# A change to a kernel

A Trainium2 kernel in raw Bass. Each change is traced through the code before it is run; then its result is given, and at the end why.

## The inputs

From the reference program:

~~~python
kernel_name = 'mk_adaln_d2_jaxref_r4_4881b5'
~~~

The reference program's inputs, by name, type and shape:

~~~text
L0_attn_query: float32 [4, 1024, 256]
L0_attn_Wq: float32 [256, 256]
L0_attn_bq: float32 [256]
L0_attn_Wk: float32 [256, 256]
L0_attn_bk: float32 [256]
L0_attn_Wv: float32 [256, 256]
L0_attn_bv: float32 [256]
L0_attn_Wo: float32 [256, 256]
L0_attn_bo: float32 [256]
L0_attn_conv_w: float32 [16, 16, 3]
L0_attn_conv_b: float32 [16]
L0_ffn_W_fc: float32 [1024, 256]
L0_ffn_W_proj: float32 [256, 1024]
L0_c: float32 [4, 256]
L0_wmod: float32 [256, 1536]
L1_attn_Wq: float32 [256, 256]
L1_attn_bq: float32 [256]
L1_attn_Wk: float32 [256, 256]
L1_attn_bk: float32 [256]
L1_attn_Wv: float32 [256, 256]
L1_attn_bv: float32 [256]
L1_attn_Wu: float32 [256, 256]
L1_attn_bu: float32 [256]
L1_attn_Wo: float32 [256, 256]
L1_attn_bo: float32 [256]
L1_attn_scale: float32 [256]
L1_ffn_Wg: float32 [256, 8]
L1_ffn_W1: float32 [8, 256, 512]
L1_ffn_W2: float32 [8, 256, 512]
L1_ffn_W3: float32 [8, 512, 256]
L1_c: float32 [4, 256]
L1_wmod: float32 [256, 1536]
~~~

## The kernel

This version passes the check below. Parts that the changes do not touch are left out, as marked.

~~~python
from contextlib import ExitStack
import numpy as np
import concourse.bass as bass
from concourse import mybir
ALU = mybir.AluOpType
ACT = mybir.ActivationFunctionType
AX = mybir.AxisListType.X
F32 = mybir.dt.float32
F32R = mybir.dt.float32r
F16 = mybir.dt.float16
BF16 = mybir.dt.bfloat16
U32 = mybir.dt.uint32
I32 = mybir.dt.int32
P = 128
# ... lines 15 to 17 left out
        for _ in range(steps):
# ... lines 19 to 33 left out
def adaln_two_layer_kernel(nc, query, Wq0, bq0, Wk0, bk0, Wv0, bv0, Wo0, bo0, conv_w, conv_b, W_fc, W_proj, c0, wmod0,
                           Wq1, bq1, Wk1, bk1, Wv1, bv1, Wu1, bu1, Wo1, bo1, scale1, Wg, W1, W2, W3, c1, wmod1, out):
    B, S, E = query.shape
    H0, _, KS = conv_w.shape
    D0 = E // H0
    H1, D1 = 8, E // 8
    F = W_fc.shape[0]
    NX, _, HID = W1.shape
    T = S // P
    C = E // P
    FC = F // P
    HC = HID // P
    G = 2
    TG = T // G
    N = S // G
    TILES = H0 * T
    NK = H0 - 1
    NMOD = 6 * E
# ... lines 52 to 75 left out
    with ExitStack() as ctx:
        def sb(name, shape, dt=F32):
            return ctx.enter_context(nc.sbuf_tensor(name, shape, dt))
        def sem(name):
            return ctx.enter_context(nc.semaphore(name))
        ident = sb("ident", [P, P])
# ... lines 82 to 92 left out
        WfcT = sb("WfcT", [P, C, F])
        WprojT = sb("WprojT", [P, FC, E])
        Wg_sb = sb("Wg_sb", [P, C, NX])
        bq_col = sb("bq_col", [P, C])
        bk_col = sb("bk_col", [P, C])
        bv_row = sb("bv_row", [P, E])
        bo0_row = sb("bo0_row", [P, E])
        bqkvu_row = sb("bqkvu_row", [P, 4 * E])
        bo1_row = sb("bo1_row", [P, E])
        scale_row = sb("scale_row", [P, E])
        filt = sb("filt", [P, C, H0, KS])
        filt_h = [sb(f"filt_h{i}", [P, C, KS]) for i in range(2)]
        convb_row = sb("convb_row", [P, H0])
        siluT = sb("siluT", [P, 2, C, B])
        X = sb("X", [P, T, E])
# ... lines 108 to 118 stand in the diff
        rstd = sb("rstd", [P, T])
        V_head = [sb(f"V_head{i}", [P, T, VW], BF16) for i in range(2)]
        exp_bias = sb("exp_bias", [P, 2])
        neg_max = sb("neg_max", [P, 2])
        row_inv = sb("row_inv", [P, T, H0])
        KV = [sb(f"KV{i}", [P, C, P]) for i in range(2)]
        kv_new = sb("kv_new", [P, C, P])
        V_rest = kv_new[:, 0, :].rearrange("p (t d) -> p t d", d=D0)
# ... lines 127 to 133 left out
        before = sb("before", [P, P], BF16)
# ... lines 135 to 142 left out
        KB = 256
# ... lines 144 to 146 left out
        arena = sb("arena", [P, 64 * KB])
        def at(kib, *shape, space=work):
            n = int(np.prod(shape))
            flat = space[:, int(kib * KB):int(kib * KB) + n]
            if len(shape) == 1:
                return flat
            if len(shape) == 2:
                return flat.rearrange("p (a b) -> p a b", b=shape[1])
            if len(shape) == 3:
                return flat.rearrange("p (a b c) -> p a b c", b=shape[1], c=shape[2])
# ... lines 157 to 168 stand in the diff
        P_both = [p.bitcast(F16) for p in P_buf]
        PT_both = [at(48 + 4 * i, S, space=arena).bitcast(F16).rearrange("p (t q) -> p t q", q=P) for i in range(RINGP)]
        P_hi = [p[:, 0:2 * KB].bitcast(F16) for p in P_buf]
        P_lo = [p[:, 2 * KB:4 * KB].bitcast(F16) for p in P_buf]
        PT_buf = [at(48 + 4 * i, S, space=arena) for i in range(RINGP)]
# ... lines 174 to 179 left out
        Q_hi = at(0, C, S, space=split)
        Q_lo = at(8, C, S, space=split)
        Kt_hi = [at(16 + 8 * i, C, S, space=split) for i in range(2)]
        Kt_lo = [at(32 + 8 * i, C, S, space=split) for i in range(2)]
        Kt = [Hn[:, :, :].rearrange("p (c a) e -> p c (a e)", c=C), hT[:, :, :]]
        hid = at(0, FC, GT)
# ... lines 186 to 237 left out
        XF = [Hn[:, :, :], hT[:, :, :].rearrange("p c (a e) -> p (c a) e", e=E), at(44, T, E), X[:, :, :]]
        gb_rows = MOD[:, 0, 0:B, :]
        score_c = ctx.enter_context(nc.psum_tensor("score_c", [P, 1024], F32))
        pv_banks = [ctx.enter_context(nc.psum_tensor(f"pv_bank{i}", [P, 512], F32)) for i in range(2)]
        bank = [score_c[:, 0:512], score_c[:, 512:1024], pv_banks[0][:, :], pv_banks[1][:, :]]
        score_a = ctx.enter_context(nc.psum_tensor("score_a", [P, 1024], F32))
        score_b = ctx.enter_context(nc.psum_tensor("score_b", [P, 1024], F32))
        scores = [score_a, score_b, score_c]
        wide = [score_a[:, 0:512], score_a[:, 512:1024], score_b[:, 0:512], score_b[:, 512:1024]]
        first_ps = [bank[0], bank[1], wide[0], wide[1]]
        qkv_ps = [bank[0], bank[1]] + wide
        pv_tiles = [b.rearrange("p (k n) -> p k n", n=64)[:, 0:2, 0:VW] for b in bank[2:4]]
        s_ident = sem("s_ident")
# ... lines 251 to 256 stand in the diff
        s_silu_ps = sem("s_silu_ps")
        s_silu_sb = sem("s_silu_sb")
        s_modps = sem("s_modps")
        s_modcp = sem("s_modcp")
        s_modrow = sem("s_modrow")
        s_modst = sem("s_modst")
        s_const = sem("s_const")
        s_moda = sem("s_moda")
# ... lines 265 to 267 left out
        s_h0 = sem("s_h0")
        s_hT0_ps = sem("s_hT0_ps")
        s_hT0 = sem("s_hT0")
        s_x = sem("s_x")
# ... lines 272 to 282 left out
        s_vhead = sem("s_vhead")
# ... lines 284 to 356 left out
        s_yo = sem("s_yo")
        s_ys = [sem(f"s_ys{s}") for s in range(2)]
# ... lines 359 to 365 stand in the diff
                          (Wo1, WoT1, None)]
        wt_banks = []
        for i, (_, dst, slot) in enumerate(square_weights):
            blocks = [stage_sq[i][:, oc, ic * P:(ic + 1) * P] for ic in range(C) for oc in range(C)]
            wt_banks.append((blocks, dst[:, :, :] if slot is None else dst[:, :, slot * E:(slot + 1) * E]))
        for ic in range(C):
            for half in range(2):
                blocks = [stage_fc[:, 4 * half + k, ic * P:(ic + 1) * P] for k in range(4)]
                wt_banks.append((blocks, WfcT[:, ic:ic + 1, half * 512:(half + 1) * 512]))
        for pair in range(FC // 2):
            blocks = [stage_proj[:, oc, f * P:(f + 1) * P] for f in (2 * pair, 2 * pair + 1) for oc in range(C)]
            wt_banks.append((blocks, WprojT[:, 2 * pair:2 * pair + 2, :]))
        x_dram = query.rearrange("b (t p) e -> b p t e", p=P)
# ... lines 379 to 381 left out
        def group_rows(dram, n):
            return dram[n // G, :, n % G * TG:(n % G + 1) * TG, :]
        a_dram = heads_dram.rearrange("b (t p) e -> b p t e", p=P)
        res_dram = resid_dram.rearrange("b (t p) e -> b p t e", p=P)
# ... lines 386 to 393 stand in the diff
            def load_batch(b, g):
                tiles = slice(g * TG, (g + 1) * TG)
                sp.dma_start(X[:, tiles, :], x_dram[b, :, tiles, :]).then_inc(s_x, 16)
            def load_mod(b):
                for l in range(2):
                    sp.dma_start(MODV[b % 2][:, l, :, :], mod_rows_dram[l, b, :].rearrange(
                        "(m e) -> m e", e=E).partition_broadcast(P)).then_inc(s_md[b % 2], 16)
            def transpose_probs(t):
# ... lines 402 to 404 left out
                    sp.wait_ge(s_pv, t - RINGP + 1)
                sp.dma_start_transpose(PT_both[r], P_both[r]).then_inc(s_pt[r], 16)
# ... lines 407 to 413 stand in the diff
                    transpose_probs(t)
                sp.wait_ge(s_att, (b + 1) * T)
# ... lines 416 to 418 left out
            def load_rows(n):
                sp.dma_start(XB[n % 4], group_rows(x_dram, n)).then_inc(s_xb[n % 4], 16)
            def middle(n):
# ... lines 422 to 425 left out
                if 0 <= done < NG:
                    sp.wait_ge(s_h[3], done + 1)
                    sp.dma_start(group_rows(res_dram, done), XB[done % 4]).then_inc(s_xres, 16)
                    if done % 2 == 1 and done // G + 2 < B:
                        load_mod(done // G + 2)
# ... lines 431 to 460 left out
                block_out_weights(k, s, e, wait)
            sp.wait_ge(s_modrow, 1)
# ... lines 463 to 472 stand in the diff
            for b in range(B):
                attention_batch(b)
            sp.wait_ge(s_h0, 2 * (B + 1))
# ... lines 476 to 492 left out
            for b in range(B):
                sp.dma_start(gb_rows[:, b, :],
                             mod_rows_dram[1, b, 5 * E:6 * E].partition_broadcast(P)).then_inc(s_fin_in, 16)
# ... lines 496 to 503 left out
            for b in range(B):
                for g in range(G):
                    tiles = slice(g * TG, (g + 1) * TG)
                    sp.wait_ge(s_fin, b * T + (g + 1) * TG)
                    sp.dma_start(out_dram[b, :, tiles, :], XF[b][:, tiles, :]).then_inc(s_out, 16)
# ... lines 509 to 518 stand in the diff
            nc.gpsimd.drain()
            nc.gpsimd.affine_select(out=ident[:, :], in_=ident[:, :], compare_op=ALU.not_equal, fill=1.0, base=0,
                                    pattern=[[-1, P]], channel_multiplier=1)
            nc.gpsimd.affine_select(out=causal[:, :], in_=causal[:, :], compare_op=ALU.is_ge, fill=0.0, base=0,
# ... lines 523 to 527 left out
            nc.gpsimd.memset(every[:, :], 1.0)
            nc.gpsimd.tensor_tensor(before[:, :], causal[:, :], ident[:, :], ALU.subtract)
            nc.gpsimd.drain()
# ... lines 531 to 536 stand in the diff
                for c in range(C):
                    pool.wait_ge(s_ktap, b * (NK * C) + (h - 1) * C + c + 1)
                    tick(0)
                    for t in (2, 1):
# ... lines 541 to 546 left out
                        last = nc.gpsimd.tensor_tensor(Kt[i][:, c, :], Kt[i][:, c, :],
                                                       tap_mid if t == 1 and c == 0 else tap, ALU.add)
# ... lines 549 to 551 left out
            def split_keys(b, h, i):
                for c in range(C):
                    pool.wait_ge(s_kt_hi, b * (H0 * C) + h * C + c + 1)
                    nc.gpsimd.tensor_tensor(Kt_lo[i][:, c, :], Kt[i][:, c, :], Kt_hi[i][:, c, :].bitcast(F32),
                                            ALU.subtract).then_inc(s_kt_lo, 1)
            def split_v(b, h, i):
# ... lines 558 to 564 left out
                nc.gpsimd.tensor_tensor(part[2], V_rest, part[1], ALU.subtract).then_inc(s_vhead, 1)
# ... lines 566 to 586 left out
            for n in range(NG + 2):
                if n < NG:
                    for j in range(TG):
                        pool.wait_ge(s_p1sb, n * 2 * TG + 2 * j + 2)
                        nc.gpsimd.tensor_tensor(T1[:, j, :], T1[:, j, :], bqkvu_row[:, :], ALU.add).then_inc(s_t1, 1)
# ... lines 592 to 638 left out
        def _(pe):
            mm = nc.tensor.matmul
            pe.wait_ge(s_ident, 1)
            pe.wait_ge(s_silu_c, 1)
            for l in range(2):
                for c in range(C):
                    k = l * C + c
# ... lines 646 to 652 stand in the diff
                    pe.wait_ge(s_modcp, 3)
                for n in range(3):
                    for c in range(C):
                        last = mm(wide[n + 1][0:B, :], siluT[:, l, c, :],
# ... lines 657 to 668 stand in the diff
                    for j in range(TG):
                        last = nc.tensor.transpose(first_ps[2 * g + c][:, j * P:(j + 1) * P],
                                                   h0[:, g * TG + j, c * P:(c + 1) * P], ident[:, :])
                    last.then_inc(s_hT0_ps, 1)
            def project_qkv(b, units):
                for u in units:
# ... lines 675 to 678 left out
                    dst = qkv_ps[u % 6]
                    if u < 8:
                        w, oc, g = (WkT0, WqT0)[u // 4], u % 2, (u % 4) // 2
                        for c in range(C):
                            last = mm(dst, w[:, c, oc * P:(oc + 1) * P], hT[:, c, g * N:(g + 1) * N],
                                      start=(c == 0), stop=(c == C - 1))
                    else:
                        for k in range(2):
                            j = 2 * (u - 8) + k
                            for c in range(C):
                                last = mm(dst[:, k * E:(k + 1) * E], hT[:, c, j * P:(j + 1) * P], WvT0[:, c, :],
                                          start=(c == 0), stop=(c == C - 1))
                    last.then_inc(s_qkv_ps, 1)
            def score_tile(b, h, hs, qt):
                i, lt = hs % 2, hs * T + qt
                if qt == 0:
                    pe.wait_ge(s_kt_lo, b * (H0 * C) + h * C + C)
# ... lines 696 to 705 left out
            def times_v(b, h, hs, qt):
                i, lt, r = hs % 2, hs * T + qt, qt % RINGP
                t = b * TILES + h * T + qt
                if qt == 0:
                    pe.wait_ge(s_vhead, b * H0 + h + 1)
# ... lines 711 to 753 left out
            def heads_out(n):
                pe.wait_ge(s_al[n % 2], 16 * (n // 2 + 1))
                if n >= 2:
                    pe.wait_ge(s_at[1], (n - 1) * TG)
                    pe.wait_ge(s_kv, kv_count((n - 1) * TG - 1 - n % G))
# ... lines 759 to 762 left out
            def ffn_in(n):
                pe.wait_ge(s_hT[1], n * C + C)
                for f in range(FC):
# ... lines 766 to 770 left out
                    else:
                        pe.wait_ge(s_relu, n * FC + f - 3)
# ... lines 773 to 776 left out
            def ffn_out(n):
                pe.wait_ge(s_hid, (n + 1) * FC)
# ... lines 779 to 795 left out
            def linear_a(n, j):
# ... lines 797 to 800 left out
                elif n + 1 < NG:
                    pe.wait_ge(s_relu, (n + 2) * FC)
# ... lines 803 to 878 left out
            def ranks(b):
                pe.wait_ge(s_onehot, b + 1)
                pe.wait_ge(s_spk, min(2 * (b * G + 4), 2 * NG))
# ... lines 882 to 977 left out
            with pe.Fori(0, B) as b:
# ... lines 979 to 988 left out
                for h in range(H0 - 2, H0):
                    attention_head(b, h, h)
                project_qkv(b + 1, range(4))
                for qt in range(T - LAG, T):
                    times_v(b, H0 - 1, H0 - 1, qt)
# ... lines 994 to 996 left out
            experts()
        @block.scalar
# ... lines 999 to 1027 stand in the diff
                nc.scalar.drain()
                nc.scalar.activation(std[:, 0:TG], ln_var[:, 0:TG], ACT.Exp, scale=-0.5).then_inc(s_std[k], 1)
            def features(n, k, dst):
                for c in range(C):
                    act.wait_ge(s_hT_ps[k], n * C + c + 1)
                    copy(dst[:, c, :], bank[c][:, :]).then_inc(s_hT[k], 1)
# ... lines 1034 to 1038 left out
            def first_features(seen, g):
                for c in range(C):
                    act.wait_ge(s_hT0_ps, seen + g * C + c + 1)
                    copy(hT[:, c, g * N:(g + 1) * N], first_ps[2 * g + c]).then_inc(s_hT0, 1)
            def keys_hi(b, h, i, c):
                copy(Kt_hi[i][:, c, :], Kt[i][:, c, :]).then_inc(s_kt_hi, 1)
            def filter_head(h, i):
                copy(filt_h[i][:, :, :], filt[:, :, bass.ds(h, 1), :].rearrange("p c h t -> p c (h t)"))
            def first_tap(h, i, c):
                nc.scalar.activation(Kt[i][:, c, :], K_raw[:, c, 0:S], ACT.Copy,
                                     scale=filt[:, c, bass.ds(h, 1), 0]).then_inc(s_ktap, 1)
            def middle_tap(h):
                nc.scalar.activation(tap_mid, K_raw[:, 0, 1:1 + S], ACT.Copy,
                                     scale=filt[:, 0, bass.ds(h, 1), 1]).then_inc(s_mid, 1)
# ... lines 1053 to 1083 left out
            def project_out(n, layer):
                for j in range(TG):
# ... lines 1086 to 1088 left out
                    copy(AT[layer][j % 2].rearrange("p a b -> p (a b)"), bank[j % 2][:, 0:E]).then_inc(s_at[layer], 1)
            def ffn_in(n):
                for f in range(FC + 1):
                    k = n * FC + f
                    if f < FC:
# ... lines 1094 to 1096 left out
                        nc.scalar.activation(relu[f % 2], wide[(f + 2) % 4], ACT.Relu).then_inc(s_relu, 1)
# ... lines 1098 to 1104 left out
            def project1(n):
                for u in range(2 * TG):
# ... lines 1107 to 1111 left out
                    copy(T1[:, j, half * 512:(half + 1) * 512], bank[u % 2][:, :]).then_inc(s_p1sb, 1)
# ... lines 1113 to 1121 left out
            def silus(n, j):
                nc.scalar.activation(T1[:, j, 2 * E:4 * E], T1[:, j, 2 * E:4 * E], ACT.Silu).then_inc(s_silu1, 1)
            def copy_qk(n, j):
# ... lines 1125 to 1129 left out
                copy(kT[t % 3].rearrange("p a b -> p (a b)"), wide[t % 2][:, E:2 * E]).then_inc(s_qkT, 1)
# ... lines 1131 to 1149 left out
            def logits(n):
                features(n, 3, hT3)
                act.wait_ge(s_logit, n + 1)
                copy(gate[0][:, n % G * TG:(n % G + 1) * TG, :],
                     bank[2][:, 0:TG * NX].rearrange("p (t x) -> p t x", x=NX)).then_inc(s_logit_sb, 1)
            def middle(n):
# ... lines 1156 to 1182 left out
                if n >= 2 and n % 2 == 1:
                    act.wait_ge(s_gap, (n - 2) // G + 1)
                    nc.scalar.activation(top[:, 3, :], top[:, 2, :], ACT.Exp).then_inc(s_gexp, 1)
            def rows_hi(k, s):
                act.wait_ge(s_xt, k + 1)
                copy(x_hi[s].rearrange("p c n -> p (c n)"), bank[0][:, :]).then_inc(s_x_hi, 1)
            def weights_hi(s, i, seen):
                act.wait_ge(s_w12[s], seen)
                copy(W12_hi[s][:, C * i:C * i + C, :], W12s[s][:, C * i:C * i + C, :]).then_inc(s_w12_hi, 1)
            def out_weights_hi(s, seen):
                act.wait_ge(s_w3[s], seen)
                copy(W3_hi[s], W3s[s]).then_inc(s_w3_hi, 1)
            def hidden(k, hc, between, reused):
                n = HC * k + hc
                act.wait_ge(s_hx, n + 1)
                nc.scalar.activation(silu[hc % 2], wide[hc][:, 0:BLK], ACT.Silu).then_inc(s_silux, 1)
# ... lines 1199 to 1202 left out
                copy(G_hi[hc], wide[hc][:, 0:BLK]).then_inc(s_g_hi, 1)
# ... lines 1204 to 1226 left out
            def weigh_first(n):
                act.wait_ge(s_yg[n % RING], 16 * TOP * (n // RING + 1))
                if n >= 2:
# ... lines 1230 to 1237 stand in the diff
                for u in range(8):
                    oc, g = u % 2, (u % 4) // 2
                    act.wait_ge(s_qkv_ps, b * 12 + u + 1)
                    if u < 4:
                        dst, bias = K_raw[:, oc, 1 + g * N:1 + (g + 1) * N], bk_col
                    else:
                        dst, bias = QT[:, oc, g * N:(g + 1) * N], bq_col
                    nc.scalar.activation(dst, qkv_ps[u % 6], ACT.Identity, bias=bias[:, oc:oc + 1]).then_inc(s_qk_act, 1)
                nc.scalar.drain()
                for c in range(C):
                    copy(Q_hi[:, c, :], QT[:, c, :]).then_inc(s_q_hi, 1)
# ... lines 1249 to 1263 left out
                for h in range(H0 - 2, H0):
# ... lines 1265 to 1271 left out
        def _(dve):
            V_ = nc.vector
            for k in range(NBK):
                V_.memset(count[:, k:k + 1], float(k))
            for x in range(NX):
                V_.memset(region[:, x:x + 1], float(x * REGION))
                V_.memset(free_row[:, x:x + 1], float(x * REGION))
            V_.memset(blockdiag[:, :], 0.0)
            for x in range(NX):
                V_.memset(rank_bonus[:, x:x + 1], float(NX - x))
# ... lines 1282 to 1309 stand in the diff
                sq = square_y[:, 0:n]
                V_.scalar_tensor_tensor(out=sq, in0=guess, scalar=-0.5, in1=guess, op0=ALU.mult, op1=ALU.mult)
                V_.drain()
                V_.scalar_tensor_tensor(out=sq, in0=v, scalar=eps, in1=sq, op0=ALU.add, op1=ALU.mult)
                V_.drain()
                V_.scalar_tensor_tensor(out=root, in0=sq, scalar=1.5, in1=guess, op0=ALU.add, op1=ALU.mult)
                V_.drain()
            def norm(n, k, dst):
                l, m, mod, x = k // 2, 3 * (k % 2), MODV[n // G % 2], XB[n % 4]
# ... lines 1319 to 1328 left out
                if k == 3 and n >= 4:
                    dve.wait_ge(s_scat, TOP * T * 16 * (n // G - 1))
                for j in range(TG):
                    V_.scalar_tensor_tensor(out=dst[:, j, :], in0=x[:, j, :], scalar=mv[:, j, 0:1],
# ... lines 1333 to 1335 left out
                for j in range(TG):
                    last = V_.scalar_tensor_tensor(out=dst[:, j, :], in0=dst[:, j, :], scalar=rstd[:, j:j + 1],
                                                   in1=mod[:, l, m, :], op0=ALU.mult, op1=ALU.add)
                last.then_inc(s_h[k], 1)
                V_.drain()
            def first_centre(b, j):
                return V_.scalar_tensor_tensor(out=h0[:, j, :], in0=X[:, j, :], scalar=mv[:, j, 0:1],
                                               in1=MODA[:, bass.ds(b, 1), 1, :].rearrange("p a e -> p (a e)"),
                                               op0=ALU.subtract, op1=ALU.mult)
            def first_scale(b, j):
                return V_.scalar_tensor_tensor(out=h0[:, j, :], in0=h0[:, j, :], scalar=rstd[:, j:j + 1],
                                               in1=MODA[:, bass.ds(b, 1), 0, :].rearrange("p a e -> p (a e)"),
# ... lines 1348 to 1354 stand in the diff
                V_.drain()
# ... lines 1356 to 1364 stand in the diff
                    last = first_scale(0, j)
                    if j % TG == TG - 1:
                        last.then_inc(s_h0, 1)
            def convolve_first_head(b):
                dve.wait_ge(s_qk_act, b * 8 + 4)
                for c in range(C):
                    V_.tensor_scalar(Kt[0][:, c, :], K_raw[:, c, 0:S], filt[:, c, 0, 0:1], None, ALU.mult)
                for t in (1, 2):
                    V_.drain()
                    for c in range(C):
                        last = V_.scalar_tensor_tensor(out=Kt[0][:, c, :], in0=K_raw[:, c, t:t + S],
                                                       scalar=filt[:, c, 0, t:t + 1], in1=Kt[0][:, c, :],
                                                       op0=ALU.mult, op1=ALU.add)
                        if t == 2:
                            last.then_inc(s_k0, 1)
            def largest(b, h, hs, qt):
# ... lines 1381 to 1384 left out
                V_.scalar_tensor_tensor(out=exp_bias[:, i:i + 1], in0=neg_max[:, i:i + 1],
                                        scalar=convb_row[:, bass.ds(h, 1)], in1=convb_row[:, bass.ds(h, 1)],
                                        op0=ALU.subtract, op1=ALU.add).then_inc(s_max, 1)
# ... lines 1388 to 1394 left out
            def sums(b, h, qt, whole):
                dve.wait_ge(s_pv, b * TILES + h * T + qt + 2)
                pv = pv_tiles[qt // 2 % 2]
                V_.reduce_sum(A[:, qt:qt + 2, bass.ds(h * D0, D0)],
                              pv[:, :, 1:VW].rearrange("p k (v d) -> p k d v", v=VP), AX)
                V_.reciprocal(row_inv[:, qt:qt + 2, bass.ds(h, 1)], pv[:, :, 0:1]).then_inc(s_sums, 1)
                if whole:
                    V_.drain()
                    for k in range(qt, qt + 2):
                        heads = A[:, k, :].rearrange("p (h d) -> p h d", d=D0)
                        V_.tensor_tensor(heads, heads, row_inv[:, k, :].unsqueeze(2).to_broadcast([P, H0, D0]),
# ... lines 1406 to 1412 stand in the diff
                elif qt < 6:
                    if qt == 2:
# ... lines 1415 to 1418 left out
                    if qt % 2 == 1:
                        last.then_inc(s_h0, 1)
            def attention_head(b, h, hs):
                next_stats, last_head = hs == H0 - 2, hs == H0 - 1
                for qt in range(T):
                    if next_stats:
                        if qt == 0:
                            dve.wait_ge(s_x, b * 32 + 64)
                        V_.bn_stats(stats[:, qt, :], X[:, qt, :])
# ... lines 1428 to 1445 left out
            def project_out(n, layer, dsts, bias):
                for i in range(2):
                    part = XB[n % 4][:, 2 * i:2 * i + 2, :]
                    dve.wait_ge(s_op[layer], n * TG + 2 * i + 2)
                    V_.tensor_tensor(prod, dsts[i].rearrange("p (k e) -> p k e", k=2),
                                     bias[:, :].unsqueeze(1).to_broadcast([P, 2, E]),
                                     ALU.add).then_inc(s_op_used[layer], 1)
# ... lines 1453 to 1457 left out
            def heads_out(n):
                dve.wait_ge(s_xb[n % 4], 16 * (n // 4 + 1))
                dve.wait_ge(s_md[n // G % 2], 32 * (n // G // 2 + 1))
# ... lines 1461 to 1487 left out
            def activate1(n):
# ... lines 1489 to 1492 left out
                for j in range(TG):
                    V_.scalar_tensor_tensor(out=T1[:, j, 0:2 * E], in0=T1[:, j, 0:2 * E], scalar=0.0, in1=EX[:, j, :],
                                            op0=ALU.max, op1=ALU.add).then_inc(s_elu, 1)
# ... lines 1496 to 1507 left out
            def sum_key_values(n, j):
# ... lines 1509 to 1518 left out
                if t % T >= 1:
                    V_.tensor_tensor(kv_new[:, :, :], ps, diag, ALU.mult)
                    V_.drain()
                    V_.tensor_tensor(KV[(t + 1) % 2][:, :, :], KV[t % 2][:, :, :], kv_new[:, :, :],
                                     ALU.add).then_inc(s_kv, 1)
                else:
                    V_.tensor_tensor(KV[(t + 1) % 2][:, :, :], ps, diag, ALU.mult).then_inc(s_kv, 1)
                V_.drain()
            def mask(n, j):
                t = n * TG + j
                for c in range(C):
# ... lines 1530 to 1532 left out
                    V_.tensor_tensor(EM[:, c, :, :], bank[2 + c][:, :].rearrange("p (h n) -> p h n", h=4),
                                     causal[:, :].unsqueeze(1).to_broadcast([P, 4, P]), ALU.mult).then_inc(s_em, 1)
# ... lines 1535 to 1558 left out
            def choose(b):
# ... lines 1560 to 1573 left out
                dve.wait_ge(s_logit_sb, G * (b + 1))
# ... lines 1575 to 1584 left out
                V_.tensor_tensor(chosen[:, :, :], one1, one2, ALU.add).then_inc(s_onehot, 1)
# ... lines 1586 to 1674 left out
            def hidden(k, hc, between=None):
# ... lines 1676 to 1682 left out
                V_.tensor_tensor(G_lo[hc], wide[hc][:, 0:BLK], G_hi[hc].bitcast(F32), ALU.subtract).then_inc(s_g, 1)
            def keep_rows(k, s, stored):
# ... lines 1685 to 1687 left out
                V_.tensor_copy(yrow[s].rearrange("p t e -> p (t e)"), bank[2 + s][:, :]).then_inc(s_yo, 1)
# ... lines 1689 to 1710 left out
            def combine(n):
# ... lines 1712 to 1714 left out
                V_.scalar_tensor_tensor(out=y, in0=y, scalar=weight_all[:, b, T + j:T + j + 1], in1=weighed[n % 2],
                                        op0=ALU.mult, op1=ALU.add)
                V_.drain()
                V_.tensor_tensor(y, y, gb_rows[:, b, :], ALU.mult)
# ... lines 1719 to 1724 stand in the diff
                        V_.memset(K_raw[:, i, edge:edge + 1], 0.0)
                V_.drain()
                convolve_first_head(b)
                for c in range(C):
                    dve.wait_ge(s_q_hi, b * C + c + 1)
                    V_.tensor_tensor(Q_lo[:, c, :], QT[:, c, :], Q_hi[:, c, :].bitcast(F32),
                                     ALU.subtract).then_inc(s_q_lo, 1)
                for c in range(C):
# ... lines 1733 to 1738 stand in the diff
                    V_.tensor_tensor(V[:, j:j + 2, :], qkv_ps[u % 6].rearrange("p (k e) -> p k e", k=2),
                                     bv_row[:, :].unsqueeze(1).to_broadcast([P, 2, E]), ALU.add).then_inc(s_v, 1)
# ... lines 1741 to 1748 left out
                for h in range(H0 - 2, H0):
# ... lines 1750 to 1775 left out
    for i, (shape, dtype) in enumerate(_OUTS):
# ... lines 1777 to 1782 left out
~~~

## The check

Each version is built for the chip and then run in the instruction-level simulator with its race detector on. The run must end, and the outputs must be finite and agree with the reference within bounds. A version can fail by a data race, a semaphore race, a deadlock, NaN or inf, wrong values, a read of memory that it has not written, or a refusal by the build. The simulator fills memory that was never written with NaN and refuses most reads of bytes that still belong to an earlier tile.

## Change 1, to the kernel above

~~~diff
--- before.py
+++ after.py
@@ -108,11 +108,6 @@
         MOD = sb("MOD", [P, 2, 6, E])
         Hn = sb("Hn", [P, T, E])
         hT = sb("hT", [P, C, S])
-        c_rows = X[0:B, 0:2, :]
-        silu_rows = X[0:B, 2:4, :]
-        mod_rows = MOD[0:B, :, :, :].rearrange("b l m e -> b l (m e)")
-        mod_tmp = Hn[0:B, 0:4, :].rearrange("b (l i) e -> b l i e", l=2)
-        mod_tmp2 = Hn[0:B, 4:8, :].rearrange("b (l i) e -> b l i e", l=2)
         stats = sb("stats", [P, T, 6])
         mv = sb("mv", [P, T, 2])
         std = sb("std", [P, T])
@@ -157,12 +152,18 @@
             raise ValueError(shape)
         MODA = MOD[:, :, :, :].rearrange("p l m e -> p (l m) e")[:, 0:2 * (B + 1), :].rearrange(
             "p (b m) e -> p b m e", m=2)
-        h0 = at(8, T, E)
+        h0 = X
+        mod_rows = at(8, 2, NMOD)[0:B]
+        mod_tmp = at(32, 2, 2, E)[0:B]
+        mod_tmp2 = at(36, 2, 2, E)[0:B]
         levels = spike_levels(STEPS, BETA, THRESHOLD)
-        stage_sq = [at(2 * i, C, E) for i in range(9)]
-        stage_fc = at(18, FC, E)
-        stage_proj = hT[:, :, :]
-        stage_mod = [at(26 + 12 * l, C, NMOD) for l in range(2)]
+        stage_sq = [at(2 * i, C, E, space=arena) for i in range(9)]
+        stage_fc = at(18, FC, E, space=arena)
+        stage_proj = at(26, C, F, space=arena)
+        stage_mod = [at(34 + 12 * l, C, NMOD, space=arena) for l in range(2)]
+        c_rows = at(58, 2, E, space=arena)[0:B]
+        silu_rows = at(60, 2, E, space=arena)[0:B]
+        silu_wide = KV[1]
         QT = at(0, C, S)
         V = at(8, T, E)
         P_buf = [at(k, S) for k in (0, 4, 16, 20)]
@@ -251,6 +252,12 @@
         s_load = sem("s_load")
         s_table = sem("s_table")
         s_loadm = sem("s_loadm")
+        s_loadc = sem("s_loadc")
+        s_load_first = sem("s_load_first")
+        s_load_qkv = sem("s_load_qkv")
+        s_silu_wide = sem("s_silu_wide")
+        s_first_ps = sem("s_first_ps")
+        s_first_shift = sem("s_first_shift")
         s_wt_ps = sem("s_wt_ps")
         s_wt_sb = sem("s_wt_sb")
         s_silu_c = sem("s_silu_c")
@@ -359,7 +366,7 @@
         s_yg = [sem(f"s_yg{i}") for i in range(RING)]
         s_half = sem("s_half")
         s_fin = sem("s_fin")
-        NLOAD = 9 + 2 + 1
+        NLOAD = 6 + 2 + 1
         NTABLE = 2 + 8 + 1 + H0
         square_weights = [(Wq0, WqT0, None), (Wk0, WkT0, None), (Wv0, WvT0, None), (Wo0, WoT0, None),
                           (Wq1, WqkvuT1, 0), (Wk1, WqkvuT1, 1), (Wv1, WqkvuT1, 2), (Wu1, WqkvuT1, 3),
@@ -386,8 +393,19 @@
         block = ctx.enter_context(nc.Block())
         @block.sync
         def _(sp):
+            mod_src = [w.rearrange("(c p) n -> p c n", p=P) for w in (wmod0, wmod1)]
+            for l, c in enumerate((c0, c1)):
+                sp.dma_start(c_rows[:, l, :], c).then_inc(s_loadc, 16)
+            sp.dma_start(stage_mod[0][:, :, 0:2 * E], mod_src[0][:, :, 0:2 * E]).then_inc(s_load_first, 16)
+            for g in range(G):
+                sp.dma_start(X[:, g * TG:(g + 1) * TG, :],
+                             x_dram[0, :, g * TG:(g + 1) * TG, :]).then_inc(s_x, 16)
             for i, (w, _, _) in enumerate(square_weights):
-                sp.dma_start(stage_sq[i], w.rearrange("(o p) i -> p o i", p=P)).then_inc(s_load, 16)
+                sp.dma_start(stage_sq[i], w.rearrange("(o p) i -> p o i", p=P)
+                             ).then_inc(s_load_qkv if i < 3 else s_load, 16)
+                if i == 2:
+                    sp.dma_start(stage_mod[0][:, :, 2 * E:NMOD], mod_src[0][:, :, 2 * E:NMOD]).then_inc(s_loadm, 16)
+                    sp.dma_start(stage_mod[1], mod_src[1]).then_inc(s_loadm, 16)
             sp.dma_start(stage_fc, W_fc.rearrange("(o p) i -> p o i", p=P)).then_inc(s_load, 16)
             sp.dma_start(stage_proj, W_proj.rearrange("(o p) i -> p o i", p=P)).then_inc(s_load, 16)
             sp.dma_start(Wg_sb[:, :, :], Wg.rearrange("(c p) x -> p c x", p=P)).then_inc(s_load, 16)
@@ -407,7 +425,7 @@
                 if t < BLANKS:
                     sp.dma_start(routed_dram[t * P:(t + 1) * P, :], blank).then_inc(s_blank, 16)
             def attention_batch(b):
-                sp.wait_ge(s_h0, 2 * (b + 1))
+                sp.wait_ge(s_hT0_ps, (b + 1) * G * C)
                 for g in range(G):
                     load_batch((b + 1) % B, g)
                 for t in range(b * TILES, (b + 1) * TILES):
@@ -463,10 +481,7 @@
             for l in range(2):
                 sp.dma_start(mod_rows_dram[l], mod_rows[:, l, :]).then_inc(s_modst, 16)
             sp.wait_ge(s_modst, 32)
-            sp.wait_ge(s_wt_sb, len(wt_banks))
-            for g in range(G):
-                load_batch(0, g)
-            for b in range(B + 1):
+            for b in range(1, B + 1):
                 sp.dma_start(MODA[:, b, :, :].rearrange("p m e -> p (m e)"),
                              mod_rows_dram[0, b % B, 0:2 * E].partition_broadcast(P)).then_inc(s_moda, 16)
             sp.wait_ge(s_ident, 1)
@@ -509,10 +524,6 @@
             sp.wait_ge(s_out, B * G * 16)
         @block.gpsimd
         def _(pool):
-            pool.dma_start(c_rows[:, 0, :], c0).then_inc(s_loadm, 16)
-            pool.dma_start(c_rows[:, 1, :], c1).then_inc(s_loadm, 16)
-            pool.dma_start(stage_mod[0], wmod0.rearrange("(c p) n -> p c n", p=P)).then_inc(s_loadm, 16)
-            pool.dma_start(stage_mod[1], wmod1.rearrange("(c p) n -> p c n", p=P)).then_inc(s_loadm, 16)
             nc.gpsimd.memset(ident[:, :], 0.0)
             nc.gpsimd.memset(causal[:, :], 1.0)
             nc.gpsimd.memset(blank, 0.0)
@@ -531,6 +542,17 @@
             for i in range(2):
                 nc.gpsimd.memset(V_head[i][:, :, 0:1], 1.0)
             nc.gpsimd.drain()
+            pool.dma_start(bq_col[:, :], bq0.rearrange("(c p) -> p c", p=P), allow_slow_non_contiguous=True).then_inc(s_table, 16)
+            pool.dma_start(bk_col[:, :], bk0.rearrange("(c p) -> p c", p=P), allow_slow_non_contiguous=True).then_inc(s_table, 16)
+            for dst, src in ((bv_row[:, :], bv0), (bo0_row[:, :], bo0), (bo1_row[:, :], bo1), (scale_row[:, :], scale1),
+                             (bqkvu_row[:, 0:E], bq1), (bqkvu_row[:, E:2 * E], bk1),
+                             (bqkvu_row[:, 2 * E:3 * E], bv1), (bqkvu_row[:, 3 * E:4 * E], bu1)):
+                pool.dma_start(dst, src.partition_broadcast(P)).then_inc(s_table, 16)
+            pool.dma_start(convb_row[:, :], conv_b.partition_broadcast(P)).then_inc(s_table, 16)
+            for i in range(H0):
+                rows = slice(D0 * (i % 8), D0 * (i % 8) + D0)
+                pool.dma_start(filt[rows, i // 8, :, :],
+                             conv_w[:, i, :].partition_broadcast(D0)).then_inc(s_table, 16)
             def tick(m):
                 return nc.gpsimd.tensor_tensor(pool_tick[:, m:m + 1], ident[:, 0:1], ident[:, 0:1], ALU.mult)
             def convolve_keys(b, h, i):
@@ -646,7 +668,21 @@
                     last = nc.tensor.transpose(wide[0][:, k * B:(k + 1) * B], silu_rows[:, l, c * P:(c + 1) * P],
                                                ident[0:B, 0:B])
             last.then_inc(s_silu_ps, 1)
-            pe.wait_ge(s_loadm, 64)
+            pe.wait_ge(s_silu_wide, 1)
+            pe.wait_ge(s_load_first, 16)
+            for c in range(C):
+                last = mm(wide[0], silu_wide[:, c, :], stage_mod[0][:, c, 0:2 * E], start=(c == 0), stop=(c == C - 1))
+            last.then_inc(s_first_ps, 1)
+            def transpose_weights(banks):
+                for i in banks:
+                    if i >= 4:
+                        pe.wait_ge(s_wt_sb, i - 3)
+                    for k, blk in enumerate(wt_banks[i][0]):
+                        last = nc.tensor.transpose(bank[i % 4][:, k * P:(k + 1) * P], blk, ident[:, :])
+                    last.then_inc(s_wt_ps, 1)
+            pe.wait_ge(s_load_qkv, 48)
+            transpose_weights(range(3))
+            pe.wait_ge(s_loadm, 32)
             pe.wait_ge(s_silu_sb, 1)
             for l in range(2):
                 if l == 1:
@@ -657,12 +693,8 @@
                                   stage_mod[l][:, c, n * 512:(n + 1) * 512], start=(c == 0), stop=(c == C - 1))
                     last.then_inc(s_modps, 1)
             pe.wait_ge(s_load, 16 * NLOAD)
-            for i, (blocks, _) in enumerate(wt_banks):
-                if i >= 4:
-                    pe.wait_ge(s_wt_sb, i - 3)
-                for k, blk in enumerate(blocks):
-                    last = nc.tensor.transpose(bank[i % 4][:, k * P:(k + 1) * P], blk, ident[:, :])
-                last.then_inc(s_wt_ps, 1)
+            transpose_weights(range(3, len(wt_banks)))
+            pe.wait_ge(s_wt_sb, len(wt_banks))
             def transpose_first(seen, g):
                 pe.wait_ge(s_h0, seen + g + 1)
                 for c in range(C):
@@ -999,29 +1031,21 @@
         def _(act):
             def copy(dst, src):
                 return nc.scalar.activation(dst, src, ACT.Copy)
-            act.dma_start(bq_col[:, :], bq0.rearrange("(c p) -> p c", p=P), allow_slow_non_contiguous=True).then_inc(s_table, 16)
-            act.dma_start(bk_col[:, :], bk0.rearrange("(c p) -> p c", p=P), allow_slow_non_contiguous=True).then_inc(s_table, 16)
-            for dst, src in ((bv_row[:, :], bv0), (bo0_row[:, :], bo0), (bo1_row[:, :], bo1), (scale_row[:, :], scale1),
-                             (bqkvu_row[:, 0:E], bq1), (bqkvu_row[:, E:2 * E], bk1),
-                             (bqkvu_row[:, 2 * E:3 * E], bv1), (bqkvu_row[:, 3 * E:4 * E], bu1)):
-                act.dma_start(dst, src.partition_broadcast(P)).then_inc(s_table, 16)
-            act.dma_start(convb_row[:, :], conv_b.partition_broadcast(P)).then_inc(s_table, 16)
-            for i in range(H0):
-                rows = slice(D0 * (i % 8), D0 * (i % 8) + D0)
-                act.dma_start(filt[rows, i // 8, :, :],
-                             conv_w[:, i, :].partition_broadcast(D0)).then_inc(s_table, 16)
-            act.wait_ge(s_loadm, 64)
+            nc.scalar.preload_act_table(ACT.Silu)
+            act.wait_ge(s_loadc, 32)
             nc.scalar.activation(silu_rows, c_rows, ACT.Silu).then_inc(s_silu_c, 1)
+            nc.scalar.preload_act_table_set("natural_log_exp_and_others")
             act.wait_ge(s_silu_ps, 1)
             copy(siluT[:, :, :, :].rearrange("p l c b -> p (l c b)"), wide[0][:, 0:2 * C * B]).then_inc(s_silu_sb, 1)
-            for l in range(2):
-                for n in range(3):
-                    act.wait_ge(s_modps, 3 * l + n + 1)
-                    copy(mod_rows[:, l, n * 512:(n + 1) * 512], wide[n + 1][0:B, :]).then_inc(s_modcp, 1)
-            for i, (_, dst) in enumerate(wt_banks):
-                act.wait_ge(s_wt_ps, i + 1)
-                copy(dst, bank[i % 4][:, :].rearrange("p (a b) -> p a b", a=dst.shape[1])).then_inc(s_wt_sb, 1)
-            act.wait_ge(s_table, 16 * NTABLE)
+            act.wait_ge(s_silu_sb, 1)
+            copy(silu_wide[:, :, :], siluT[:, 0, :, 0:1].to_broadcast([P, C, P])).then_inc(s_silu_wide, 1)
+            act.wait_ge(s_first_ps, 1)
+            copy(MODA[:, 0, 0, :], wide[0][:, 0:E]).then_inc(s_first_shift, 1)
+            def keep_weights(banks):
+                for i in banks:
+                    out_w = wt_banks[i][1]
+                    act.wait_ge(s_wt_ps, i + 1)
+                    copy(out_w, bank[i % 4][:, :].rearrange("p (a b) -> p a b", a=out_w.shape[1])).then_inc(s_wt_sb, 1)
             def roots(n, k):
                 act.wait_ge(s_var[k], n + 1)
                 nc.scalar.activation(ln_var[:, 0:TG], mv[:, 0:TG, 1], ACT.Ln, bias=eps_ln[:, 0:1])
@@ -1230,8 +1254,14 @@
                     act.wait_ge(s_fin, n - 1)
                 nc.scalar.activation(weighed[n % 2], Yg[:, TOP * (n % RING), :], ACT.Copy,
                                      scale=weight_all[:, n // T, n % T:n % T + 1]).then_inc(s_half, 1)
-            nc.scalar.preload_act_table_set("natural_log_exp_and_others")
+            keep_weights(range(3))
             first_roots(1)
+            for l in range(2):
+                for n in range(3):
+                    act.wait_ge(s_modps, 3 * l + n + 1)
+                    copy(mod_rows[:, l, n * 512:(n + 1) * 512], wide[n + 1][0:B, :]).then_inc(s_modcp, 1)
+            keep_weights(range(3, len(wt_banks)))
+            act.wait_ge(s_table, 16 * NTABLE)
             for g in range(G):
                 first_features(0, g)
             with act.Fori(0, B) as b:
@@ -1282,28 +1312,6 @@
             V_.drain()
             for h in range(4):
                 V_.memset(blockdiag[32 * h:32 * h + 32, 32 * h:32 * h + 32], 1.0)
-            dve.wait_ge(s_table, 16 * NTABLE)
-            isd = float(1.0 / np.sqrt(D0))
-            V_.tensor_scalar(filt[:, :, :, :], filt[:, :, :, :], isd, None, ALU.mult)
-            V_.drain()
-            dve.wait_ge(s_modcp, 6)
-            m6 = mod_rows[:, :, :].rearrange("b l (m e) -> b l m e", e=E)
-            for m in (1, 4):
-                V_.tensor_scalar(m6[:, :, m, :], m6[:, :, m, :], 1.0, None, ALU.add)
-            for i, m in enumerate((2, 5)):
-                V_.tensor_scalar(mod_tmp[:, :, i, :], m6[:, :, m, :], -1.0, None, ALU.mult)
-                V_.tensor_scalar(mod_tmp2[:, :, i, :], m6[:, :, m, :], 0.0, 2.0, ALU.is_ge, ALU.mult)
-            V_.drain()
-            for i, m in enumerate((2, 5)):
-                V_.tensor_tensor(mod_tmp[:, :, i, :], mod_tmp[:, :, i, :], m6[:, :, m, :], ALU.max)
-            V_.tensor_scalar(mod_tmp2[:, :, :, :], mod_tmp2[:, :, :, :], -1.0, None, ALU.add)
-            V_.drain()
-            V_.tensor_scalar(mod_tmp[:, :, :, :], mod_tmp[:, :, :, :], 0.25, None, ALU.max)
-            V_.drain()
-            for i, m in enumerate((2, 5)):
-                V_.tensor_tensor(m6[:, :, m, :], mod_tmp[:, :, i, :], mod_tmp2[:, :, i, :], ALU.mult)
-            V_.drain()
-            V_.memset(mod_tmp[:, 0, 0, 0:1], 0.0).then_inc(s_modrow, 1)
             def row(b, l, m, n):
                 return MODV[b % 2][:, l, m:m + 1, :].to_broadcast([P, n, E])
             def sharpen(v, eps, guess, root, n):
@@ -1348,7 +1356,6 @@
                                                op0=ALU.mult, op1=ALU.add)
             def first_norm():
                 dve.wait_ge(s_x, 32)
-                dve.wait_ge(s_moda, 16 * (B + 1))
                 V_.memset(neg_max[:, :], 0.0).then_inc(s_afree, 16)
                 for j in range(T):
                     V_.bn_stats(stats[:, j, :], X[:, j, :])
@@ -1356,9 +1363,12 @@
                 for j in range(T):
                     last = V_.bn_aggr(mv[:, j, :], stats[:, j, :])
                 last.then_inc(s_var0, 1)
+                dve.wait_ge(s_first_shift, 1)
+                V_.tensor_scalar(MODA[:, 0, 1, :], wide[0][:, E:2 * E], 1.0, None, ALU.add)
                 V_.drain()
                 for j in range(T):
                     first_centre(0, j)
+                V_.drain()
                 dve.wait_ge(s_std0, 1)
                 sharpen(mv[:, :, 1], 1e-5, std[:, :], rstd[:, :], T)
                 for j in range(T):
@@ -1406,7 +1416,7 @@
                                          ALU.mult).then_inc(s_att, 1)
             def next_norm(b, qt):
                 if qt == 0:
-                    dve.wait_ge(s_vhead, b * H0 + H0)
+                    dve.wait_ge(s_moda, 16 * B)
                 if qt < 2:
                     for j in range(TG * qt, TG * qt + TG):
                         first_centre(b + 1, j)
@@ -1719,6 +1729,28 @@
                 V_.drain()
                 V_.tensor_tensor(XF[b][:, j, :], XF[b][:, j, :], y, ALU.add).then_inc(s_fin, 1)
             first_norm()
+            dve.wait_ge(s_table, 16 * NTABLE)
+            isd = float(1.0 / np.sqrt(D0))
+            V_.tensor_scalar(filt[:, :, :, :], filt[:, :, :, :], isd, None, ALU.mult)
+            V_.drain()
+            dve.wait_ge(s_modcp, 6)
+            m6 = mod_rows[:, :, :].rearrange("b l (m e) -> b l m e", e=E)
+            for m in (1, 4):
+                V_.tensor_scalar(m6[:, :, m, :], m6[:, :, m, :], 1.0, None, ALU.add)
+            for i, m in enumerate((2, 5)):
+                V_.tensor_scalar(mod_tmp[:, :, i, :], m6[:, :, m, :], -1.0, None, ALU.mult)
+                V_.tensor_scalar(mod_tmp2[:, :, i, :], m6[:, :, m, :], 0.0, 2.0, ALU.is_ge, ALU.mult)
+            V_.drain()
+            for i, m in enumerate((2, 5)):
+                V_.tensor_tensor(mod_tmp[:, :, i, :], mod_tmp[:, :, i, :], m6[:, :, m, :], ALU.max)
+            V_.tensor_scalar(mod_tmp2[:, :, :, :], mod_tmp2[:, :, :, :], -1.0, None, ALU.add)
+            V_.drain()
+            V_.tensor_scalar(mod_tmp[:, :, :, :], mod_tmp[:, :, :, :], 0.25, None, ALU.max)
+            V_.drain()
+            for i, m in enumerate((2, 5)):
+                V_.tensor_tensor(m6[:, :, m, :], mod_tmp[:, :, i, :], mod_tmp2[:, :, i, :], ALU.mult)
+            V_.drain()
+            V_.memset(mod_tmp[:, 0, 0, 0:1], 0.0).then_inc(s_modrow, 1)
             with dve.Fori(0, B) as b:
                 for i in range(C):
                     for edge in (0, S + 1):
@@ -1733,6 +1765,7 @@
                     dve.wait_ge(s_kt_hi, b * (H0 * C) + c + 1)
                     V_.tensor_tensor(Kt_lo[0][:, c, :], Kt[0][:, c, :], Kt_hi[0][:, c, :].bitcast(F32),
                                      ALU.subtract).then_inc(s_kt_lo, 1)
+                dve.wait_ge(s_modst, 32)
                 for u in range(8, 12):
                     j = 2 * (u - 8)
                     dve.wait_ge(s_qkv_ps, b * 12 + u + 1)
~~~

### Trace

1. The hunks in order.
 - Views c_rows, silu_rows, mod_rows, mod_tmp and mod_tmp2 leave X, MOD and Hn.
 - h0 becomes X. mod_rows takes work 8..20 KiB, mod_tmp 32..36, mod_tmp2 36..40. Staging and the silu rows go to arena 0..62, and silu_wide is KV[1].
 - Six semaphores are added.
 - NLOAD becomes 9.
 - SP loads c rows, part of wmod0, x and the weights at the start.
 - attention_batch waits on s_hT0_ps; SP drops its s_wt_sb wait and the b=0 MODA load.
 - Pool loses the mod loads and gains the tables.
 - PE gains a broadcast matmul into wide[0] and splits the weight transposes.
 - ACT is reordered; its copies and roots interleave.
 - DVE moves the table scaling and mod arithmetic after first_norm; next_norm waits on s_moda instead of s_vhead; an s_modst wait precedes the V writes.

2. Shapes. wide[0] is 512 columns and is read as 0:E and E:2E, so E=256, C=2, T=8, S=1024 and NMOD=1536. XF has four entries, so B=4. stage_sq fills 0..18, stage_fc 18..26, stage_proj 26..34, stage_mod 34..46 and 46..58, c_rows 58..60 and silu_rows 60..62, all below 64. They are disjoint. MODA needs 2*(4+1)=10 of MOD's 12 rows.

3. Load counts. The first three square weights give s_load_qkv 48, which PE awaits. The other six, plus stage_fc, stage_proj and Wg, give 9*16, matching `NLOAD = 6 + 2 + 1`. s_loadc reaches 32, s_load_first 16, and s_loadm 32 from two DMAs. The Trainium skill states in its DMA page that only the full count means all data landed; every wait here asks for the full total of its semaphore.

4. Is wide[0] safe? PE transposes silu into it; ACT copies it to siluT, waits s_silu_sb, then writes silu_wide. PE's matmul waits `s_silu_wide, 1`, so ACT's read is over. silu_wide[:, c, :] holds batch 0's value in all 128 columns, so every output row is batch 0's shift and scale. ACT reads 0:E and increments s_first_shift; DVE waits for that before reading E:2E. The PSUM page of the Trainium skill makes simultaneous reads of one bank and quadrant a collision, and this wait separates them. PE next writes wide[0] in transpose_first, behind s_h0, which follows DVE's read.

5. Other PSUM banks. Weights 0..2 use bank[0..2]; the mod products use wide[1..3], with l=1 behind s_modcp 3. Bank 3 takes weight 3; i=4 waits s_wt_sb 1. The later transpose_first writes bank[0], bank[1] and wide[1] only after `pe.wait_ge(s_wt_sb, len(wt_banks))`, and ACT's mod copies precede those weight copies. The banks close.

6. Can the new order deadlock? ACT: silu, first shift, weights 0..2, first_roots, mods, remaining weights, s_table. first_roots needs s_var0, which DVE increments before `dve.wait_ge(s_first_shift, 1)`. PE's l=1 waits for ACT copies whose own waits are only on l=0 products. Pool's table DMAs have no wait in front of them. SP's s_modrow comes from DVE after s_modcp 6. No cycle appears.

7. first_norm in place. X arrives with s_x 32. bn_stats reads X, bn_aggr and the MODA scale row are drained, then first_centre overwrites X, a new drain follows, and first_scale follows sharpen's drains. MODA[:, 0, 0] is ACT's copy, awaited. The order shift then scale matches first_centre using m=1 and first_scale adding m=0.

8. X reloaded under a reader? For b=0, PE's four groups of transposes give s_hT0_ps 4, and SP waits `(b + 1) * G * C` = 4. For b=3 it is 16. PE's transposes follow s_h0, so DVE is done too. s_x then reaches b*32+64 for the statistics. s_moda has B DMAs (1..4), 64, matching `16 * B`; b=4 supplies batch 0 for the last next_norm.

9. After the last batch, does SP's `s_h0, 2 * (B + 1)` still suffice if the later loads reuse X, now read by PE as well? SP has first waited s_att B*T. The last sums need times_v tiles that PE issues after project_qkv(b + 1, ...), which needs features made from the last transposes. So those PE reads are over.

10. Removal of `dve.wait_ge(s_vhead, b * H0 + H0)`. It guarded h0 over V at work 8..16; h0 has left. V's next overwrite by DVE waits s_qkv_ps for units 8..11, behind PE's times_v, which waited s_vhead for head H0-1. The pool's V reads are therefore ordered.

11. mod_rows at 8..20 lies under V (8..16) and P_buf[2] (16..20). DMAs read it until s_modst 32. DVE waits that before V; the softmax writes to P_buf need s_max from DVE's heads, later in DVE order. QT at 0..8 is clear. The places of A, K_raw, tap_mid and blank are in left-out lines. The old staging at work 0..50 already covered 8..20 and 32..40, so a constant set early cannot be there. Whether K_raw is there is not decidable from the print.

12. filt scaling now follows s_h0. Does ACT read filt too early? s_h0 no longer covers it. first_tap also reads K_raw's edge column, which DVE memsets at the loop head, after the scaling; the passing order needs ACT to wait for DVE there, and s_k0 follows both. The position of filter_head is left out. DVE's own uses follow in program order, with a drain.

13. Table readers. ACT waits s_table before first_features and before any bias use; DVE waits it before filt, bv_row and convb_row. Pool's bqkvu_row add waits s_p1sb, from ACT after s_table. KV[1] as silu_wide is read long before sum_key_values overwrites it.

14. Legality. DVE reads one PSUM tensor and writes SBUF; ACT writes SBUF; Pool's DMAs are plain. Whether `preload_act_table` exists is not shown; its sibling with a set name is used in the passing code.

15. No printed line breaks an order or a value. The riskiest new access is in-place h0 in X against the next batch's load, closed by `sp.wait_ge(s_hT0_ps, (b + 1) * G * C)`. The hidden risk is an early ACT read of filt or an overlap at work 32..40. The forecast is a pass.

Verdict before the run: it passes the check (chance of passing: 72 in 100).

### Result

The version passed the check. It also gave the right result on a Trainium2 chip.

## Why change 1 passed

A near version failed with a data race:

~~~text
PsumBankConflict: PSUM bank conflict (core 0): DVE READ(score_a) and the earlier Activation READ(score_a) both use PSUM bank 4, partitions 0-31, and nothing orders them: the earlier instruction is Activation instruction #4 and engine DVE is only synchronized with Activation instructions through #3.
Prior Instruction I-9345 : ACT Activation wait:S[s_first_ps]>=1 out=[dt.float32@MOD_set:[[3072, 128], [1, 256]]] in=[dt.float32@score_a_set:[[1024, 128], [1, 256]], 0, 1, 0] func=ActivationFunctionType.Copy  update:S[s_first_shift]++1
[cut]
~~~

From that version to this one:

~~~diff
--- before.py
+++ after.py
@@ -1364,5 +1364,5 @@
                     last = V_.bn_aggr(mv[:, j, :], stats[:, j, :])
                 last.then_inc(s_var0, 1)
-                dve.wait_ge(s_first_ps, 1)
+                dve.wait_ge(s_first_shift, 1)
                 V_.tensor_scalar(MODA[:, 0, 1, :], wide[0][:, E:2 * E], 1.0, None, ALU.add)
                 V_.drain()
@@ -1370,5 +1370,4 @@
                     first_centre(0, j)
                 V_.drain()
-                dve.wait_ge(s_first_shift, 1)
                 dve.wait_ge(s_std0, 1)
                 sharpen(mv[:, :, 1], 1e-5, std[:, :], rstd[:, :], T)
~~~

The delicate place is the product in `wide[0]`, the first half of `score_a`: 512 fp32 columns, one 2 KiB bank. ACT copies columns 0:256 with `copy(MODA[:, 0, 0, :], wide[0][:, 0:E])`, and DVE reads columns 256:512 for `MODA[:, 0, 1, :]`. The columns are disjoint, but the bank and partitions are the same.

Here DVE first waits `dve.wait_ge(s_first_shift, 1)`, which ACT's copy itself increments, so the two reads cannot overlap.

The near version waited `s_first_ps` there. That says only that PE has finished, and it releases ACT and DVE together. Its `s_first_shift` wait came after `first_centre`, soon enough for the shift row that `first_scale` reads, but too late for the bank. The message names this pair: ACT instruction I-9345, waiting on `s_first_ps` and updating `s_first_shift`, against a DVE read of `score_a`, bank 4, partitions 0-31, with DVE synchronized only through ACT instruction #3.

The deciding rule is in the PSUM skill page, and the message agrees: two engines may not access one bank and quadrant at once, reads against reads included. The page measured ScalarE and VectorE reads at disjoint columns raising `PSUM_COLLISION`. The near version on a chip: not run.

The trace in hindsight. The forecast was right. Step 4 decided it: it closed the ACT and DVE reads of `wide[0]` with the `s_first_shift` wait, under the bank and quadrant rule that the near version broke. Step 15 ranked the reload of X as riskiest; the near run does not test that access.



Steps 9, 10, 11 and 12 rested partly on left-out lines: the `hT` waits in `project_qkv`, when PE issues units 8 to 11, the place of `K_raw`, and where `filter_head` is called. The simulator pass settles for this build that no race was found there, and that `preload_act_table` is accepted, which step 14 left open.

To carry over. When a change makes two engines read halves of one PSUM bank in the same quadrant, check that something orders the second read after the first, such as a wait on a semaphore the first reader increments, since waiting on the producing matmul releases both and disjoint columns do not separate them.
